# A change to a kernel

A Trainium2 kernel in raw Bass. Each change is traced through the code before it is run; then its result is given, and at the end why.

## The reference

~~~python
import numpy as np
import jax
import jax.numpy as jnp
def _softmax(x, axis=-1):
    return jax.nn.softmax(x, axis=axis)
def _gelu(x):
    return jax.nn.gelu(x, approximate=True)
def _silu(x):
    return jax.nn.silu(x)
def _sigmoid(x):
    return jax.nn.sigmoid(x)
def _layernorm(x, axis=-1, eps=1e-05):
    m = jnp.mean(x, axis=axis, keepdims=True)
    v = jnp.var(x, axis=axis, keepdims=True)
    return (x - m) / jnp.sqrt(v + eps)
def _scatter_add(tgt, idx, src, axis=0):
    return tgt.at[idx].add(src)
def _segment_sum(src, seg, n):
    return jax.ops.segment_sum(src, seg, n)
kernel_name = 'mk_seq_preln_d1_jaxref_r8_251525'
def setup_inputs(seed: int=0):
    np.random.seed(seed)
    _w = jnp.asarray
    def _L0_attn_setup():
        import jax, jax.numpy as jnp
        import numpy as np
        B, S, IN_DIM, D_MODEL, NUM_HEADS = (4, 256, 128, 128, 16)
        HEAD_DIM = D_MODEL // NUM_HEADS
        CAUSAL = True
        NEG = -9000000000000000.0
        def _xavier(key, shape):
            fan_out, fan_in = shape
            limit = (6.0 / (fan_in + fan_out)) ** 0.5
            return jax.random.uniform(key, shape, jnp.float32, -limit, limit)
        key = jax.random.key(seed)
        ks = jax.random.split(key, 5)
        x = jax.random.normal(ks[0], (B, S, IN_DIM), jnp.float32)
        Wq = _xavier(ks[1], (D_MODEL, IN_DIM))
        Wk = _xavier(ks[2], (D_MODEL, IN_DIM))
        Wv = _xavier(ks[3], (D_MODEL, IN_DIM))
        Wo = _xavier(ks[4], (D_MODEL, D_MODEL))
        bq = jnp.zeros((D_MODEL,), jnp.float32)
        bk = jnp.zeros((D_MODEL,), jnp.float32)
        bv = jnp.zeros((D_MODEL,), jnp.float32)
        bo = jnp.zeros((D_MODEL,), jnp.float32)
        return {'x': x, 'Wq': Wq, 'bq': bq, 'Wk': Wk, 'bk': bk, 'Wv': Wv, 'bv': bv, 'Wo': Wo, 'bo': bo}
    _L0_attn_in = _L0_attn_setup()
    def _L0_ffn_setup():
        import jax, jax.numpy as jnp
        import numpy as np
        B, S, H, I, E = (2, 512, 128, 64, 8)
        key = jax.random.key(seed)
        ks = jax.random.split(key, 5)
        scale_h = 1.0 / np.sqrt(H)
        scale_i = 1.0 / np.sqrt(I)
        return {'hidden_states': jax.random.normal(ks[0], (B, S, H), dtype=jnp.float32), 'gate_w': jax.random.normal(ks[1], (E, H), dtype=jnp.float32) * scale_h, 'w_gate': jax.random.normal(ks[2], (E, I, H), dtype=jnp.float32) * scale_h, 'w_up': jax.random.normal(ks[3], (E, I, H), dtype=jnp.float32) * scale_h, 'w_down': jax.random.normal(ks[4], (E, H, I), dtype=jnp.float32) * scale_i}
    _L0_ffn_in = _L0_ffn_setup()
    _d = {'L0_attn_x': _L0_attn_in['x'], 'L0_attn_Wq': _L0_attn_in['Wq'], 'L0_attn_bq': _L0_attn_in['bq'], 'L0_attn_Wk': _L0_attn_in['Wk'], 'L0_attn_bk': _L0_attn_in['bk'], 'L0_attn_Wv': _L0_attn_in['Wv'], 'L0_attn_bv': _L0_attn_in['bv'], 'L0_attn_Wo': _L0_attn_in['Wo'], 'L0_attn_bo': _L0_attn_in['bo'], 'L0_ffn_gate_w': _L0_ffn_in['gate_w'], 'L0_ffn_w_gate': _L0_ffn_in['w_gate'], 'L0_ffn_w_up': _L0_ffn_in['w_up'], 'L0_ffn_w_down': _L0_ffn_in['w_down']}
    _x0 = _d['L0_attn_x']
    _d['L0_attn_x'] = jax.random.normal(jax.random.fold_in(jax.random.key(seed), 1), (4, 1024, 128), dtype=_x0.dtype)
    del _x0
    return _d
def reference(L0_attn_x, L0_attn_Wq, L0_attn_bq, L0_attn_Wk, L0_attn_bk, L0_attn_Wv, L0_attn_bv, L0_attn_Wo, L0_attn_bo, L0_ffn_gate_w, L0_ffn_w_gate, L0_ffn_w_up, L0_ffn_w_down):
    def _L0_attn_ref(x, Wq, bq, Wk, bk, Wv, bv, Wo, bo):
        import jax, jax.numpy as jnp
        import numpy as np
        B, S, IN_DIM, D_MODEL, NUM_HEADS = (4, 256, 128, 128, 16)
        HEAD_DIM = D_MODEL // NUM_HEADS
        CAUSAL = True
        NEG = -9000000000000000.0
        def _xavier(key, shape):
            fan_out, fan_in = shape
            limit = (6.0 / (fan_in + fan_out)) ** 0.5
            return jax.random.uniform(key, shape, jnp.float32, -limit, limit)
        batch, seq, _ = x.shape
        q = x @ Wq.T + bq
        k = x @ Wk.T + bk
        v = x @ Wv.T + bv
        def split(t):
            return t.reshape(batch, seq, NUM_HEADS, HEAD_DIM).transpose(0, 2, 1, 3)
        q, k, v = (split(q), split(k), split(v))
        scores = jnp.einsum('bhqd,bhkd->bhqk', q, k) / jnp.sqrt(jnp.float32(HEAD_DIM))
        if CAUSAL:
            mask = jnp.tril(jnp.ones((seq, seq), bool))
            scores = jnp.where(mask, scores, jnp.float32(NEG))
        attn = jax.nn.softmax(scores, axis=-1)
        out = jnp.einsum('bhqk,bhkd->bhqd', attn, v)
        out = out.transpose(0, 2, 1, 3).reshape(batch, seq, D_MODEL)
        return out @ Wo.T + bo
    def _L0_ffn_ref(hidden_states, gate_w, w_gate, w_up, w_down):
        import jax, jax.numpy as jnp
        import numpy as np
        B, S, H, I, E = (2, 512, 128, 64, 8)
        b, s, h = hidden_states.shape
        x = hidden_states.reshape(-1, h)
        logits = x @ gate_w.T
        top_v = jnp.max(logits, axis=-1)
        sel = jnp.argmax(logits, axis=-1)
        rw = jax.nn.sigmoid(top_v)
        out = jnp.zeros_like(x)
        n_exp = gate_w.shape[0]
        for e in range(n_exp):
            mask = (sel == e).astype(x.dtype)
            xs = x * (rw * mask)[:, None]
            g = xs @ w_gate[e].T
            u = xs @ w_up[e].T
            out = out + u * jax.nn.silu(g) @ w_down[e].T
        return out.reshape(b, s, h)
    x = L0_attn_x
    x = x + _L0_attn_ref(_layernorm(x, axis=-1), L0_attn_Wq, L0_attn_bq, L0_attn_Wk, L0_attn_bk, L0_attn_Wv, L0_attn_bv, L0_attn_Wo, L0_attn_bo)
    x = x + _L0_ffn_ref(_layernorm(x, axis=-1), L0_ffn_gate_w, L0_ffn_w_gate, L0_ffn_w_up, L0_ffn_w_down)
    return x
_drawn_inputs = setup_inputs
def setup_inputs(seed=0):
    import zlib
    import numpy as np
    out = dict(_drawn_inputs(seed))
    spreads = {'L0_attn_bq': (0.0, 0.1),
     'L0_attn_bk': (0.0, 0.1),
     'L0_attn_bv': (0.0, 0.1),
     'L0_attn_bo': (0.0, 0.1)}
    factors = {}
    for name, (base, spread) in spreads.items():
        noise = np.random.default_rng([zlib.crc32(name.encode()), seed]).standard_normal(out[name].shape)
        drawn = base * np.exp(spread * noise) if base else spread * noise
        out[name] = jnp.asarray(drawn.astype(out[name].dtype))
    for name, factor in factors.items():
        out[name] = (out[name] * factor).astype(out[name].dtype)
    return out
~~~

## The kernel

This version passes the check below. Parts that the changes do not touch are left out, as marked.

~~~python
import concourse.bass as bass
from concourse import mybir
from contextlib import ExitStack
FP32 = mybir.dt.float32
BF16 = mybir.dt.bfloat16
ALU = mybir.AluOpType
ACT = mybir.ActivationFunctionType
AX = mybir.AxisListType
P = 128
BATCH, SEQ, DIM = 4, 1024, 128
HEADS, HD = 16, 8
EXPERTS, INNER = 8, 64
PAIRS = EXPERTS // 2
HALF = 512
TPH = HALF // P
TILES = BATCH * SEQ // P
STEPS = BATCH * SEQ // HALF
GH = 4
UNITS = BATCH * HEADS // GH
PART_ROWS = ((0, 3), (3, 2), (5, 1))
ROWS = 6 * HD
ROWS_M = ROWS + 3
EPS = 1e-5
SCALE = float(HD) ** -0.5
MASKED = -1e30
SLOTS = [(c, j, max(0, P * j - HALF * c), HALF - max(0, P * j - HALF * c))
         for c in range(2) for j in range(TPH * (c + 1))]
DIAG = [i for i, (c, j, _, _) in enumerate(SLOTS) if j >= TPH * c]
LAST = {c: max(i for i, s in enumerate(SLOTS) if s[0] == c) for c in range(2)}
PIECES = []
# ... lines 31 to 36 left out
ROT = len(PIECES) + 2
FIRST = len(PIECES) + 1
# ... lines 39 to 59 left out
    return out
def uses(order):
# ... lines 62 to 68 stand in the diff
    ctx = ExitStack()
    with ctx:
        def sb(name, shape, dt=FP32):
            return ctx.enter_context(nc.sbuf_tensor(name, shape, dt))
        def sem(name):
            return ctx.enter_context(nc.semaphore(name))
        w_qkv = sb("w_qkv", [P, 3, DIM])
        w_o = sb("w_o", [P, DIM])
        w_gate = sb("w_gate", [P, EXPERTS])
        w_g = sb("w_g", [P, EXPERTS * INNER])
        w_u = sb("w_u", [P, EXPERTS * INNER])
        w_d = sb("w_d", [P, PAIRS, DIM])
        b_qk = sb("b_qk", [P, 2])
        b_v = sb("b_v", [P, 1])
        b_o = sb("b_o", [P, DIM])
# ... lines 84 to 89 stand in the diff
        v_sb = sb("v_sb", [P, UNITS, SEQ // P, GH, HD])
        stats = sb("stats", [P, 2, TPH, 6])
# ... lines 92 to 94 left out
        xn = sb("xn", [P, 2, TPH, DIM])
        xn_t = sb("xn_t", [P, 2, HALF])
        qk = sb("qk", [P, 2, 2, HALF])
        rest = sb("rest", [P, 2, 2, HALF])
# ... lines 99 to 102 left out
        prob = sb("prob", [P, 3, GH, HALF])
# ... lines 104 to 106 left out
        top = sb("top", [P, TPH, GH])
        top_rest = sb("top_rest", [P, 2, TPH, GH])
        top_part = sb("top_part", [P, 2, TPH, 3, GH], BF16)
# ... lines 110 to 122 stand in the diff
        hidden, silu = prob[:, 0, :, :], prob[:, 1, 0:2, :]
# ... lines 124 to 130 stand in the diff
        k_rows_set = sem("k_rows_set")
        const_set = sem("const_set")
# ... lines 133 to 144 left out
        part2_set = pair_of("part2_set")
# ... lines 146 to 153 left out
        exp_done = sem("exp_done")
        diag_done = sem("diag_done")
        values_mm = sem("values_mm")
        sum_set = sem("sum_set")
        sum_out = pair_of("sum_out")
        rot_mm = sem("rot_mm")
        rot_free = sem("rot_free")
        top_set = sem("top_set")
        top_part_set = sem("top_part_set")
# ... lines 163 to 171 stand in the diff
        rstd3 = sem("rstd3")
        xn3 = sem("xn3")
        xn_turned = sem("xn_turned")
        xn_t3 = sem("xn_t3")
# ... lines 176 to 192 stand in the diff
        def hold(eng, s, value):
            eng.wait_ge(s, value)
            if not isinstance(value, int):
                eng.sem_inc(held, 1)
        class Chain:
            def __init__(self, eng, s):
                self.eng, self.s, self.base, self.n = eng, s, 0, 0
            def link(self, ins):
                self.n += 1
                ins.then_inc(self.s, 1)
                hold(self.eng, self.s, self.base + self.n)
        def looped(eng, count, body, per_iteration, chain=None):
            start = chain.n if chain else 0
            with eng.Fori(0, count) as i:
                if chain:
                    chain.base, chain.n = i * per_iteration, start
                body(i)
                if chain:
                    assert chain.n == start + per_iteration, (chain.n, start)
            if chain:
                chain.base, chain.n = 0, start + count * per_iteration
# ... lines 214 to 219 stand in the diff
            return t * (3 * per) + (per * k + more)
        def rot(t, k, r):
            return at(ROT, t, k, FIRST + r)
# ... lines 223 to 226 left out
        def _(sp):
            for s in split_out + sum_out + y_out + [s for k in top_in for s in k]:
                sp.sem_inc(s, 16)
            def load_x(n):
                sp.dma_start(x_sb[:, bass.ds(n * TPH, TPH), :],
                             x_tiles[:, bass.ds(n * TPH, TPH), :]).then_inc(x_in, 16)
            load_x(0)
# ... lines 234 to 239 stand in the diff
            def send_parts(b, h):
                sp.wait_ge(part3_set[h], b + 2)
                sp.dma_start(split[:, :, bass.ds(b * GH, GH), :, :]
# ... lines 243 to 262 left out
            def send_sums(t, k, c):
                sp.wait_ge(sum_set, at(2, t, k, c + 2))
                for g in range(GH):
                    sp.dma_start(sums[bass.ds(at(1, t, k), 1), g, :, c * HALF:(c + 1) * HALF],
                                 sum_sb[32 * g:32 * g + HD + 1, c, :]).then_inc(sum_out[c], 16)
# ... lines 268 to 271 left out
            for h in range(2):
                sp.wait_ge(split_out[h], 32)
            sp.wait_ge(q_rows_set, 1)
            sp.wait_ge(k_rows_set, 1)
            load_rows(0, 0)
            with sp.Fori(1, BATCH) as b:
                for h in range(2):
# ... lines 279 to 286 stand in the diff
                sp.wait_ge(split_out[h], 16 * BATCH + 16)
            sp.wait_ge(rot_free, turn_use(LEAD, 0, 1) + 1)
            send_top(0, 0, 0)
            def step(t, k, load, rows):
                nt, nk = (t, k + 1) if k < 2 else (t + 1, 0)
                lt, lk = (t, k + 2) if k < 1 else (t + 1, k - 1)
                order = FULL if rows else TAIL
                sp.wait_ge(rot_free, rot(t, k, turn_use(order, 1, 0) + 1))
                send_top(t, k, 1)
                if load:
                    sp.wait_ge(scores_mm, at(24, t, k, 1))
                    load_rows(at(1, lt, lk), lk)
                send_sums(t, k, 0)
                if rows:
                    sp.wait_ge(rot_free, rot(t, k, turn_use(order, 0, 1) + 1))
                    send_top(nt, nk, 0)
                send_sums(t, k, 1)
            with sp.Fori(0, LOOPS - 1) as t:
                for k in range(3):
# ... lines 306 to 330 stand in the diff
                    load_attn(t + 1, h)
                    store(t, h)
            for h in range(2):
                store(BATCH - 1, h)
            for h in range(2):
                sp.wait_ge(y_out[h], 16 * BATCH + 16)
        @block.gpsimd
        def _(pool):
            chain = Chain(pool, pool_chain)
            g = nc.gpsimd
            for s in part3_set:
                pool.sem_inc(s, 1)
            chain.link(g.memset(ident[:], 0.0))
            chain.link(g.affine_select(out=ident[:], in_=ident[:], pattern=[[-1, P]], base=0,
                                       channel_multiplier=1, compare_op=ALU.not_equal, fill=1.0))
            g.tensor_copy(ident_b[:], ident[:]).then_inc(const_set, 1)
            g.memset(minus_half[:], -0.5).then_inc(const_set, 1)
            chain.link(g.memset(causal[:], 0.0))
            g.affine_select(out=causal[:, HALF - P:], in_=causal[:, HALF - P:], pattern=[[-1, P]], base=0,
                            channel_multiplier=1, compare_op=ALU.is_ge, fill=MASKED).then_inc(const_set, 1)
# ... lines 351 to 361 stand in the diff
            def third(b, h):
                hold(pool, part2_set[h], b + 2)
                g.tensor_tensor(part[:, h, :, 2, :], rest[:, h, :, :], part[:, h, :, 1, :],
# ... lines 365 to 392 left out
            pool.wait_ge(rot_free, 16)
            split_top(0)
            def add_bo(i):
                for j in range(TPH):
# ... lines 397 to 412 stand in the diff
                        hold(pool, rot_free, rot(t, k, r - 2))
                        split_top(0)
                    if e[0] == "scores" and e[1] in DIAG:
                        i, p = e[1], e[2]
                        hold(pool, exp_done, at(24, t, k, 2 + 2 * i + p + 1))
                        blockv = prob[:, i % 3, 2 * p:2 * p + 2, 0:P]
                        g.affine_select(out=blockv, in_=blockv, pattern=[[0, 2], [1, P]], base=0,
                                        channel_multiplier=-1, compare_op=ALU.is_ge,
                                        fill=0.0).then_inc(diag_done, 1)
                        if rows and i == 8 and p == 0:
                            hold(pool, values_mm, at(12, t, k, 3 + 1))
                            copy_v(at(1, nt, nk), nk)
                if rows:
                    hold(pool, top_set, at(1, t, k, 2))
                    split_top(1)
            def three(t):
# ... lines 429 to 459 stand in the diff
            for s in xn_t_set + qk_set + v_set + [sum_set]:
                act.sem_inc(s, 1)
            act.wait_ge(qkv_in, 16 * 5)
            def copy_xn(b, h):
                act.wait_ge(turned[h], b + 2)
                act.wait_ge(v_mm[h], b + 1)
                a.activation(xn_t[:, h, :], ps[:, 4 * h, :], ACT.Copy).then_inc(xn_t_set[h], 1)
            def copy_qkv(b, h):
                act.wait_ge(qk_mm[h], b + 1)
                act.wait_ge(part2_set[h], b + 1)
# ... lines 470 to 476 left out
                last.then_inc(qk_set[h], 1)
                hold(act, v_mm[h], b + 2)
                a.activation(v_sb[:, bass.ds(b * GH, GH), h * TPH:(h + 1) * TPH, :, :]
                             .rearrange("p u j g d -> p u j (g d)"),
                             ps[:, 4 * h + 3, :].rearrange("p (j u f) -> p u j f", j=TPH, u=GH),
                             ACT.Copy).then_inc(v_set[h], 1)
# ... lines 483 to 488 left out
            copy_qkv(BATCH - 1, 0)
# ... lines 490 to 501 stand in the diff
                        act.wait_ge(scores_mm, at(24, t, k, e + 1))
                        if p == 0:
                            act.wait_ge(values_mm, at(12, t, k, i + 1))
# ... lines 505 to 533 stand in the diff
                if more:
                    copy_xn3(n + 1, 1 - h)
                back(n4, 1)
                if more:
                    tanh(n + 1, 1 - h)
# ... lines 539 to 544 stand in the diff
                    steps(t * 8 + 4 * h, t * 2 + (h + 1), h)
            steps(8 * (BATCH - 1), STEPS - 1, 0)
            steps(8 * (BATCH - 1) + 4, STEPS, 1, False)
        @block.vector
# ... lines 549 to 556 stand in the diff
                    last = v.bn_stats(stats[:, h, i, :], src(i))
                chain.link(last)
                for i in range(TPH):
                    last = v.bn_aggr(moments[:, h, i, :], stats[:, h, i, :])
                last.then_inc(done, 1)
            def normalise(src, h, done):
                for i in range(TPH):
                    last = v.tensor_scalar(xn[:, h, i, :], src(i), moments[:, h, i, 0:1], rstd[:, h, i:i + 1],
                                           ALU.subtract, ALU.mult)
                last.then_inc(done, 1)
# ... lines 567 to 575 left out
            def take_parts(b, h):
# ... lines 577 to 581 left out
                v.tensor_copy(part[:, h, :, 1, :], rest[:, h, :, :]).then_inc(part2_set[h], 1)
# ... lines 583 to 588 stand in the diff
                take_parts(t, 0)
# ... lines 590 to 592 left out
            looped(dve, BATCH - 1, phase1, 4, chain)
# ... lines 594 to 600 stand in the diff
                    return v.tensor_tensor_reduce(
                        out=junk[:, bank, 0:cols], in0=ps[:, 5 + bank, 0:cols], in1=causal[:, HALF - cols:],
# ... lines 603 to 605 left out
            def turn(c, bank):
                src = ps[0:12, 5 + bank, :].bitcast(BF16)[:, 0:HALF]
# ... lines 608 to 617 left out
            def step(t, k, rows):
                order = uses(FULL if rows else TAIL)
                kb, tb = (k - 1, t) if k else (2, t - 1)
                for r, e in enumerate(order):
                    if e[0] == "turn" and e[1] == 1:
                        hold(dve, top_in[kb][1], (tb + 1) * 16 + 16)
                    if e[0] == "turn" and e[1] == 0:
                        hold(dve, top_in[k][0], t * 16 + 32)
                    hold(dve, rot_mm, rot(t, k, r + 1))
                    ins = piece(e[1], r % 3) if e[0] == "piece" else turn(e[1], r % 3)
                    ins.then_inc(rot_free, 1)
                if rows:
                    join(rot(t, k, len(order)))
            with dve.Fori(0, LOOPS) as t:
# ... lines 632 to 661 stand in the diff
                    last = v.tensor_scalar(xs[:, h, i, :], xn[:, h, i, :], weight[:, h, i:i + 1], None, ALU.mult)
                last.then_inc(xs_set, 1)
# ... lines 664 to 684 stand in the diff
                if more:
# ... lines 686 to 691 left out
            def two(t):
# ... lines 693 to 698 left out
        def _(pe):
# ... lines 700 to 711 stand in the diff
                turn_tiles(xn[:, h], 4 * h).then_inc(turned[h], 1)
            def project(b, h):
                pe.wait_ge(xn_t_set[h], b + 2)
                pe.wait_ge(qk_set[h], b + 1)
                for side in range(2):
                    last = mm(ps[:, 4 * h + 1 + side, :], w_qkv[:, side, :], xn_t[:, h, :], start=True, stop=True)
                last.then_inc(qk_mm[h], 1)
# ... lines 719 to 722 left out
                last.then_inc(v_mm[h], 1)
# ... lines 724 to 739 left out
            def turn_top(c, bank):
                bank_b = ps[0:12, 5 + bank, :].bitcast(BF16)
                for i in range(TPH):
                    last = nc.tensor.transpose(bank_b[:, i * P:(i + 1) * P],
# ... lines 744 to 746 left out
            for r, e in enumerate(uses(LEAD)):
                if r >= 3:
                    pe.wait_ge(rot_free, r - 2)
                if e[0] == "turn":
                    pe.wait_ge(top_part_set, 1)
# ... lines 752 to 758 stand in the diff
                for e in (FULL if rows else TAIL):
                    if e[0] == "scores":
                        i, p = e[1], e[2]
                        c, j, q0, n = SLOTS[i]
                        x0 = 2 * i + p
                        if p == 0 and j == 0:
                            pe.wait_ge(top_in[k][c], t * 16 + 32)
                        pe.wait_ge(exp_done, at(24, t, k, x0 + 1))
                        for s in range(2):
                            last = mm(ps[:, 2 * (x0 % 2) + s, 0:n],
                                      k_rows[:, k, 2 * p + s, j * P:(j + 1) * P],
                                      q_rows[:, k, 2 * p + s, c * HALF + q0:(c + 1) * HALF],
                                      start=True, stop=True)
                        last.then_inc(scores_mm, 1)
                    elif e[0] == "values":
                        i = e[1]
                        c, j, q0, n = SLOTS[i]
                        if i == 0:
                            pe.wait_ge(v_unit_set, at(1, t, k, 1))
                        if j == 0:
                            pe.wait_ge(sum_set, at(2, t, k, c + 1))
                        if i in DIAG:
                            pe.wait_ge(diag_done, at(2 * len(DIAG), t, k, 2 * DIAG.index(i) + 2))
                        else:
                            pe.wait_ge(exp_done, at(24, t, k, 2 + 2 * i + 2))
                        for g in range(GH):
# ... lines 785 to 790 stand in the diff
                            first_piece = False
                        if e[0] == "turn":
                            pe.wait_ge(top_part_set, at(2, t, k, 2 if e[1] else 3))
                        pe.wait_ge(rot_free, rot(t, k, rot_before(r) + 1))
                        ins = rows_piece(e[1], nk, r % 3) if e[0] == "piece" else turn_top(e[1], r % 3)
                        ins.then_inc(rot_mm, 1)
                        r += 1
            pe.sem_inc(values_mm, 3)
# ... lines 799 to 867 stand in the diff
                for h in range(2):
# ... lines 869 to 880 left out
    rows = EXPERTS * INNER
# ... lines 882 to 897 left out
~~~

## The check

Each version is built for the chip and then run in the instruction-level simulator with its race detector on. The run must end, and the outputs must be finite and agree with the reference within bounds. A version can fail by a data race, a semaphore race, a deadlock, NaN or inf, wrong values, a read of memory that it has not written, or a refusal by the build. The simulator fills memory that was never written with NaN and refuses most reads of bytes that still belong to an earlier tile. The race detector takes semaphore waits and drains, with what follows from them, as order. Queue order serves between TensorE's matmuls and transposes, except in the row-tile case below; on another engine it does not order a compute instruction's write after an earlier compute instruction's read, whatever the distance. It also counts as data races, when nothing orders them, two engines on one PSUM bank and 32-partition quadrant, reads included; two matmuls from different row tiles of one tiling mode into one bank and quadrant; and two Pool instructions in which different Q7 cores both read or both write the same 16 partitions, the cores being counted from each operand's start partition. A wait on an engine's compute instruction covers its earlier compute instructions. Most reads of SBUF or PSUM bytes last written under another tensor's name are refused, padding included.

## Change 1, to the kernel above

~~~diff
--- before.py
+++ after.py
@@ -62,7 +62,6 @@
     return [e for e in order if e[0] in ("piece", "turn")]
 def layer_kernel(nc, x, wq_t, wk_t, wv_t, wo_t, bq, bk, bv, bo, gate_t, wg_t, wu_t, wd_t, out):
     split = nc.dram_tensor("split_parts", (2, 3, UNITS, HD, GH * SEQ), BF16, kind="Internal").ap()
-    inverse = nc.dram_tensor("inverse_sums", (UNITS * GH, SEQ), FP32, kind="Internal").ap()
     sums = nc.dram_tensor("value_sums", (UNITS, GH, HD + 1, SEQ), FP32, kind="Internal").ap()
     x_tiles = x.rearrange("b (n p) f -> p (b n) f", p=P)
     out_tiles = out.rearrange("b (n p) f -> p (b n) f", p=P)
@@ -84,6 +83,7 @@
         ident = sb("ident", [P, P])
         ident_b = sb("ident_b", [P, P], BF16)
         causal = sb("causal", [P, HALF])
+        shut = sb("shut", [EXPERTS, EXPERTS * INNER], BF16)
         ramp = sb("ramp", [P, TPH, EXPERTS])
         minus_half = sb("minus_half", [P, TPH])
         x_sb = sb("x_sb", [P, TILES, DIM])
@@ -110,13 +110,12 @@
         top_rows = sb("top_rows", [12, 2, HALF], BF16)
         sum_sb = sb("sum_sb", [P, 2, HALF])
         numer, denom = qk[:, 0, :, :], qk[:, 1, :, :]
-        attn, gated = rest[:, 0, :, :], rest[:, 1, :, :]
-        sums_all = prob[:, 2, 0, :]
+        attn = rest[:, 0, :, :]
         best = sb("best", [P, 2, TPH])
         hit = sb("hit", [P, 2, TPH, EXPERTS])
         first = sb("first", [P, 2, TPH])
-        chosen = sb("chosen", [P, 2, TPH, EXPERTS], BF16)
-        picked = sb("picked", [P, 2, TPH, EXPERTS * INNER], BF16)
+        refused = sb("refused", [P, 2, TPH, EXPERTS], BF16)
+        refused_t = sb("refused_t", [EXPERTS, HALF], BF16)
         weight = sb("weight", [P, 2, TPH])
         xs = sb("xs", [P, 2, TPH, DIM])
         xs_t = sb("xs_t", [P, 2, HALF])
@@ -124,7 +123,12 @@
         y = sb("y", [P, 2, TPH, DIM])
         ps = ctx.enter_context(nc.psum_tensor("ps", [P, 8, HALF], FP32))
         BANK_V = 4
+        BANK_PROJ, BANK_TURN, BANK_ROUTE, BANK_GATE, BANK_UP, BANK_DOWN = 5, 6, 7, 0, 2, 4
         weights_in = sem("weights_in")
+        bias_in = sem("bias_in")
+        bv_wide_set = sem("bv_wide_set")
+        bias_mm = sem("bias_mm")
+        bias_set = sem("bias_set")
         qkv_in = sem("qkv_in")
         x_in = sem("x_in")
         q_rows_set = sem("q_rows_set")
@@ -163,9 +167,6 @@
         v_unit_set = sem("v_unit_set")
         bo_added = sem("bo_added")
         attn_in = pair_of("attn_in")
-        sums_in = sem("sums_in")
-        inv_set = sem("inv_set")
-        inv_out = sem("inv_out")
         attn_set = sem("attn_set")
         proj_mm = sem("proj_mm")
         moments3 = sem("moments3")
@@ -176,17 +177,16 @@
         logit_mm = sem("logit_mm")
         best_set = sem("best_set")
         tanh_set = sem("tanh_set")
-        chosen_set = sem("chosen_set")
-        picked_set = sem("picked_set")
+        refused_set = sem("refused_set")
+        refused_turned = sem("refused_turned")
+        refused_t_set = sem("refused_t_set")
         xs_set = sem("xs_set")
         xs_turned = sem("xs_turned")
         xs_t_set = sem("xs_t_set")
         gate_mm = sem("gate_mm")
         up_mm = sem("up_mm")
-        pick_mm = sem("pick_mm")
         silu_set = sem("silu_set")
         hidden_set = sem("hidden_set")
-        gated_set = sem("gated_set")
         down_mm = sem("down_mm")
         y_set = sem("y_set")
         y_out = pair_of("y_out")
@@ -214,6 +214,7 @@
         LOOPS = (UNITS - 1) // 3
         FULL = unit_order(True, True)
         LEAD = unit_order(True, False)
+        FRONT = (4, 6, 8)
         TAIL = unit_order(False, True)
         assert len(uses(FULL)) == ROT and len(uses(LEAD)) == FIRST
         def at(per, t, k, more=0):
@@ -234,6 +235,8 @@
             for dst, src in ((w_qkv[:, 0, :], wq_t), (w_qkv[:, 1, :], wk_t), (w_qkv[:, 2, :], wv_t),
                              (b_qk[:, 0:1], bq), (b_qk[:, 1:2], bk)):
                 sp.dma_start(dst, src).then_inc(qkv_in, 16)
+            for dst, src in ((b_v[:], bv), (w_o[:], wo_t), (b_o[:], bo.to_broadcast((P, DIM)))):
+                sp.dma_start(dst, src).then_inc(bias_in, 16)
             with sp.Fori(1, STEPS) as n:
                 sp.wait_ge(x_in, n * 16)
                 load_x(n)
@@ -279,8 +282,7 @@
                     send_parts(b, h)
             sp.wait_ge(k_rows_set, 3)
             load_rows(1, 1)
-            for dst, src in ((b_v[:], bv), (b_o[:], bo.to_broadcast((P, DIM))),
-                             (w_o[:], wo_t), (w_gate[:], gate_t), (w_g[:], wg_t), (w_u[:], wu_t),
+            for dst, src in ((w_gate[:], gate_t), (w_g[:], wg_t), (w_u[:], wu_t),
                              (w_d[:], wd_t.rearrange("(q r) f -> r q f", q=PAIRS))):
                 sp.dma_start(dst, src).then_inc(weights_in, 16)
             for h in range(2):
@@ -306,25 +308,23 @@
                     step(t, k, True, True)
             for k in range(3):
                 step(LOOPS - 1, k, k < 2, True)
+            def load_attn(b, h):
+                tokens = slice(h * HALF, (h + 1) * HALF)
+                units = sums[bass.ds(b * GH, GH), :, :, tokens]
+                sp.dma_start(numer[:, h, :], units[:, :, 0:HD, :].rearrange("u g d t -> (u g) d t")
+                             ).then_inc(attn_in[h], 16)
+                sp.dma_start(denom[:, h, :], units[:, :, HD:HD + 1, :].rearrange("u g d t -> (u g) d t")
+                             .to_broadcast((HEADS, HD, HALF))).then_inc(attn_in[h], 16)
+            for h in range(2):
+                sp.wait_ge(sum_out[h], 64 * GH + 16)
+                load_attn(0, h)
             step(LOOPS, 0, False, False)
             for c in range(2):
                 sp.wait_ge(sum_out[c], 64 * UNITS + 16)
-            sp.dma_start(sums_all, sums[:, :, HD, :].rearrange("u g t -> (u g) t")).then_inc(sums_in, 16)
-            sp.wait_ge(inv_set, 1)
-            sp.dma_start(inverse, sums_all).then_inc(inv_out, 16)
-            sp.wait_ge(inv_out, 16)
-            def load_attn(b, h):
-                tokens = slice(h * HALF, (h + 1) * HALF)
-                sp.dma_start(numer[:, h, :], sums[bass.ds(b * GH, GH), :, 0:HD, tokens]
-                             .rearrange("u g d t -> (u g) d t")).then_inc(attn_in[h], 16)
-                sp.dma_start(denom[:, h, :], inverse[bass.ds(b * HEADS, HEADS), None, tokens]
-                             .to_broadcast((HEADS, HD, HALF))).then_inc(attn_in[h], 16)
             def store(t, h):
                 sp.wait_ge(y_set, t * 2 + (h + 2))
                 sp.dma_start(out_tiles[:, bass.ds(t * (2 * TPH) + h * TPH, TPH), :],
                              y[:, h, :, :]).then_inc(y_out[h], 16)
-            load_attn(0, 0)
-            load_attn(0, 1)
             with sp.Fori(0, BATCH - 1) as t:
                 for h in range(2):
                     sp.wait_ge(attn_set, t * 2 + (h + 1))
@@ -351,11 +351,16 @@
             for e in range(EXPERTS):
                 last = g.memset(ramp[:, :, e:e + 1], float(EXPERTS - e))
             last.then_inc(const_set, 1)
+            chain.link(g.memset(shut[:], MASKED))
+            chain.link(g.affine_select(out=shut[:], in_=shut[:], pattern=[[1, EXPERTS * INNER]], base=0,
+                                       channel_multiplier=-INNER, compare_op=ALU.is_ge, fill=0.0))
+            g.affine_select(out=shut[:], in_=shut[:], pattern=[[-1, EXPERTS * INNER]], base=INNER - 1,
+                            channel_multiplier=INNER, compare_op=ALU.is_ge, fill=0.0).then_inc(const_set, 1)
             g.memset(k_rows[:, 0], -1.0).then_inc(k_rows_set, 1)
             def rsqrt(h, dst_sem):
                 chain.link(g.tensor_scalar(spread[:, h, :], moments[:, h, :, 1], EPS, None, ALU.add))
                 g.tensor_tensor(rstd[:, h, :], spread[:, h, :], minus_half[:], ALU.pow).then_inc(dst_sem, 1)
-            pool.wait_ge(const_set, 4)
+            pool.wait_ge(const_set, 5)
             def rsqrt1(b, h):
                 hold(pool, moments_set[h], b + 1)
                 rsqrt(h, rstd_set[h])
@@ -397,16 +402,18 @@
                     last = g.tensor_tensor(x_sb[:, bass.ds(i * TPH + j, 1), :],
                                            x_sb[:, bass.ds(i * TPH + j, 1), :], b_o[:, None, :], ALU.add)
                 last.then_inc(bo_added, 1)
-            pool.wait_ge(weights_in, 16 * 7)
+            pool.wait_ge(bias_set, 1)
             with pool.Fori(0, STEPS) as i:
                 add_bo(i)
             pool.wait_ge(top_set, 1)
             split_top(1)
-            def step(t, k, rows):
+            def step(t, k, rows, between=None):
                 nt, nk = (t, k + 1) if k < 2 else (t + 1, 0)
                 order = FULL if rows else TAIL
-                r, d = 0, 0
+                r = 0
                 for e in order:
+                    if between and e[0] == "values":
+                        between(e[1])
                     if e[0] in ("piece", "turn"):
                         r += 1
                     if e == ("piece", ENDS[0] + 2):
@@ -429,31 +436,24 @@
                 for k in range(3):
                     step(t, k, True)
             looped(pool, LOOPS, three, 18, chain)
-            step(LOOPS, 0, False)
             def weigh(b, h):
                 hold(pool, attn_in[h], b * 32 + 32)
-                chain.link(g.tensor_tensor(attn[:, h, :], numer[:, h, :], denom[:, h, :], ALU.mult))
-                g.tensor_scalar(attn[:, h, :], attn[:, h, :], b_v[:], None, ALU.add).then_inc(attn_set, 1)
-            def pick(n, h):
-                hold(pool, chosen_set, n)
-                g.tensor_copy(picked[:, h].rearrange("p n (e i) -> p (n e) i", e=EXPERTS),
-                              chosen[:, h].rearrange("p n e -> p (n e)")[:, :, None]
-                              .to_broadcast((P, TPH * EXPERTS, INNER))).then_inc(picked_set, 1)
+                g.tensor_tensor(attn[:, h, :], numer[:, h, :], denom[:, h, :], ALU.mult).then_inc(attn_set, 1)
             def rsqrt3(n, h):
                 hold(pool, moments3, n)
                 rsqrt(h, rstd3)
-            weigh(0, 0)
-            rsqrt3(1, 0)
-            weigh(0, 1)
-            pick(1, 0)
-            rsqrt3(2, 1)
+            def lead_in(i):
+                if i == FRONT[0]:
+                    weigh(0, 0)
+                    weigh(0, 1)
+                    rsqrt3(1, 0)
+                    rsqrt3(2, 1)
+            step(LOOPS, 0, False, lead_in)
             def two(t):
                 for h in range(2):
                     weigh(t + 1, h)
-                    pick(t * 2 + (h + 2), 1 - h)
                     rsqrt3(t * 2 + (h + 3), h)
-            looped(pool, BATCH - 1, two, 4, chain)
-            pick(STEPS, 1)
+            looped(pool, BATCH - 1, two, 2, chain)
         @block.scalar
         def _(act):
             a = nc.scalar
@@ -490,12 +490,11 @@
             copy_xn(BATCH - 1, 1)
             copy_qkv(BATCH - 1, 1)
             act.sem_inc(exp_done, 2)
-            chunk_end = {LAST[0] + 1: 0}
             def take_sums(t, k, c):
                 act.wait_ge(values_mm, at(12, t, k, 3 + LAST[c] + 1))
                 act.wait_ge(sum_out[c], at(64, t, k, 16))
                 a.activation(sum_sb[:, c, :], ps[:, BANK_V, :], ACT.Copy).then_inc(sum_set, 1)
-            def step(t, k):
+            def step(t, k, between=None):
                 for i, (c, j, q0, n) in enumerate(SLOTS):
                     for p in range(2):
                         e = 2 * i + p
@@ -505,29 +504,39 @@
                         a.activation(prob[:, i % 3, 2 * p:2 * p + 2, 0:n],
                                      ps[:, 2 * (e % 2):2 * (e % 2) + 2, 0:n], ACT.Exp,
                                      scale=SCALE).then_inc(exp_done, 1)
-                    if i in chunk_end:
-                        take_sums(t, k, chunk_end[i])
+                    if i == LAST[0] + 1:
+                        take_sums(t, k, 0)
+                    if between:
+                        between(i)
                 take_sums(t, k, 1)
             with act.Fori(0, LOOPS) as t:
                 for k in range(3):
                     step(t, k)
-            step(LOOPS, 0)
             def copy_xn3(n, h):
                 act.wait_ge(xn_turned, n)
-                a.activation(xn_t[:, h, :], ps[:, 1, :], ACT.Copy).then_inc(xn_t3, 1)
+                a.activation(xn_t[:, h, :], ps[:, BANK_TURN, :], ACT.Copy).then_inc(xn_t3, 1)
             def tanh(n, h):
                 act.wait_ge(best_set, n)
                 a.activation(weight[:, h, :], best[:, h, :], ACT.Tanh, scale=0.5).then_inc(tanh_set, 1)
+            def copy_refused(n):
+                act.wait_ge(refused_turned, n)
+                a.activation(refused_t[:], ps[0:EXPERTS, BANK_ROUTE, :].bitcast(BF16)[:, HALF:],
+                             ACT.Copy).then_inc(refused_t_set, 1)
             def copy_xs(n, h):
                 act.wait_ge(xs_turned, n)
-                a.activation(xs_t[:, h, :], ps[:, 1, :], ACT.Copy).then_inc(xs_t_set, 1)
+                a.activation(xs_t[:, h, :], ps[:, BANK_TURN, :], ACT.Copy).then_inc(xs_t_set, 1)
+            def lead_in(i):
+                if i == FRONT[1] + 1:
+                    copy_xn3(1, 0)
+                if i == FRONT[2] + 1:
+                    tanh(1, 0)
+            step(LOOPS, 0, lead_in)
             def back(n4, pr):
                 act.wait_ge(gate_mm, n4 + (pr + 1))
-                act.wait_ge(gated_set, n4 + (pr + 1))
-                a.activation(silu[:, pr % 2, :], ps[:, 2 + pr % 2, :], ACT.Silu).then_inc(silu_set, 1)
+                act.wait_ge(hidden_set, n4 + (pr + 1))
+                a.activation(silu[:, pr % 2, :], ps[:, BANK_GATE + pr % 2, :], ACT.Silu).then_inc(silu_set, 1)
             act.sem_inc(silu_set, 2)
-            copy_xn3(1, 0)
-            tanh(1, 0)
+            copy_refused(1)
             copy_xs(1, 0)
             def steps(n4, n, h, more=True):
                 back(n4, 0)
@@ -539,6 +548,7 @@
                 back(n4, 2)
                 back(n4, 3)
                 if more:
+                    copy_refused(n + 1)
                     copy_xs(n + 1, 1 - h)
             with act.Fori(0, BATCH - 1) as t:
                 for h in range(2):
@@ -549,8 +559,10 @@
         def _(dve):
             chain = Chain(dve, dve_chain)
             v = nc.vector
-            for s in part2_set + [y_set, hidden_set]:
+            for s in part2_set + [y_set]:
                 dve.sem_inc(s, 1)
+            dve.wait_ge(bias_in, 16 * 3)
+            v.tensor_copy(xs[:, 0, 0, :], b_v[:].to_broadcast((P, DIM))).then_inc(bv_wide_set, 1)
             v.memset(q_rows[:].rearrange("p k g t -> p (k g t)").bitcast(FP32), 0.0).then_inc(q_rows_set, 1)
             def count_moments(src, h, done):
                 for i in range(TPH):
@@ -583,6 +595,8 @@
             measure(0, 0)
             measure(0, 1)
             scale(0, 0)
+            dve.wait_ge(bias_mm, 1)
+            v.tensor_tensor(b_o[:], b_o[:], ps[:, 7, 0:DIM], ALU.add).then_inc(bias_set, 1)
             def phase1(t):
                 measure(t + 1, 0)
                 scale(t, 1)
@@ -594,7 +608,7 @@
             scale(BATCH - 1, 1)
             take_parts(BATCH - 1, 0)
             take_parts(BATCH - 1, 1)
-            dve.wait_ge(const_set, 4)
+            dve.wait_ge(const_set, 5)
             def piece(n, bank):
                 qt, head, k0, cols, diag = PIECES[n]
                 if diag:
@@ -632,30 +646,28 @@
                 for k in range(3):
                     step(t, k, True)
             step(LOOPS, 0, False)
-            dve.wait_ge(sums_in, 16)
-            v.reciprocal(sums_all, sums_all).then_inc(inv_set, 1)
             def x1_of(b, h):
                 return x_sb[:, bass.ds(b * (2 * TPH) + h * TPH, TPH), :]
             def residual(n, b, h):
                 hold(dve, bo_added, n)
                 hold(dve, proj_mm, n)
-                chain.link(v.tensor_tensor(x1_of(b, h), ps[:, 0, :].rearrange("p (n f) -> p n f", n=TPH),
+                chain.link(v.tensor_tensor(x1_of(b, h), ps[:, BANK_PROJ, :].rearrange("p (n f) -> p n f", n=TPH),
                                            x1_of(b, h), ALU.add))
                 count_moments(x_of(b, h), h, moments3)
                 hold(dve, rstd3, n)
                 normalise(x_of(b, h), h, xn3)
             def route(n, h):
                 hold(dve, logit_mm, n)
-                logits = ps[:, 7, 0:TPH * EXPERTS].rearrange("p (n e) -> p n e", n=TPH)
+                logits = ps[:, BANK_ROUTE, 0:TPH * EXPERTS].rearrange("p (n e) -> p n e", n=TPH)
                 v.tensor_reduce(best[:, h, :], logits, AX.X, ALU.max).then_inc(best_set, 1)
                 hold(dve, best_set, n)
                 chain.link(v.tensor_tensor(hit[:, h], logits,
                                            best[:, h, :, None].to_broadcast((P, TPH, EXPERTS)), ALU.is_equal))
                 chain.link(v.tensor_tensor(hit[:, h], hit[:, h], ramp[:], ALU.mult))
                 chain.link(v.tensor_reduce(first[:, h, :], hit[:, h], AX.X, ALU.max))
-                v.tensor_tensor(chosen[:, h], hit[:, h],
+                v.tensor_tensor(refused[:, h], hit[:, h],
                                 first[:, h, :, None].to_broadcast((P, TPH, EXPERTS)),
-                                ALU.is_equal).then_inc(chosen_set, 1)
+                                ALU.not_equal).then_inc(refused_set, 1)
                 hold(dve, tanh_set, n)
                 chain.link(v.tensor_scalar(weight[:, h, :], weight[:, h, :], 0.5, 0.5, ALU.mult, ALU.add))
                 for i in range(TPH):
@@ -664,21 +676,17 @@
             def back(n4, pr):
                 hold(dve, up_mm, n4 + (pr + 1))
                 hold(dve, silu_set, n4 + (pr + 3))
-                v.tensor_tensor(gated[:, pr % 2, :], ps[:, 4 + pr % 2, :], silu[:, pr % 2, :],
-                                ALU.mult).then_inc(gated_set, 1)
-                hold(dve, gated_set, n4 + (pr + 3))
-                hold(dve, pick_mm, n4 + (pr + 1))
-                v.tensor_tensor(hidden[:, pr, :], ps[:, 6, :], gated[:, pr % 2, :],
+                v.tensor_tensor(hidden[:, pr, :], ps[:, BANK_UP + pr % 2, :], silu[:, pr % 2, :],
                                 ALU.mult).then_inc(hidden_set, 1)
             def finish(n, b, h):
                 hold(dve, down_mm, n)
                 hold(dve, y_out[h], b * 16 + 16)
-                v.tensor_tensor(y[:, h, :, :], ps[:, 7, :].rearrange("p (n f) -> p n f", n=TPH),
+                v.tensor_tensor(y[:, h, :, :], ps[:, BANK_DOWN, :].rearrange("p (n f) -> p n f", n=TPH),
                                 x1_of(b, h), ALU.add).then_inc(y_set, 1)
-            dve.sem_inc(gated_set, 2)
+            dve.sem_inc(hidden_set, 2)
             residual(1, 0, 0)
+            residual(2, 0, 1)
             route(1, 0)
-            residual(2, 0, 1)
             def steps(n4, n, b, h, nb=None, more=True):
                 back(n4, 0)
                 back(n4, 1)
@@ -700,12 +708,14 @@
             mm = nc.tensor.matmul
             for s in turned + v_mm:
                 pe.sem_inc(s, 1)
-            pe.wait_ge(const_set, 4)
+            pe.wait_ge(const_set, 5)
             pe.wait_ge(qkv_in, 16 * 5)
             def turn_tiles(src, bank):
                 for i in range(TPH):
                     last = nc.tensor.transpose(ps[:, bank, i * P:(i + 1) * P], src[:, i, :], ident[:])
                 return last
+            pe.wait_ge(bv_wide_set, 1)
+            mm(ps[:, 7, 0:DIM], xs[:, 0, 0, :], w_o[:], start=True, stop=True).then_inc(bias_mm, 1)
             def turn1(b, h):
                 pe.wait_ge(xn_set[h], b + 1)
                 pe.wait_ge(xn_t_set[h], b + 1)
@@ -752,7 +762,7 @@
                 bank = (r + 1) % 3
                 ins = rows_piece(e[1], 0, bank) if e[0] == "piece" else turn_top(0, bank)
                 ins.then_inc(rot_mm, 1)
-            def step(t, k, rows):
+            def step(t, k, rows, between=None):
                 nt, nk = (t, k + 1) if k < 2 else (t + 1, 0)
                 r = 0
                 first_piece = True
@@ -785,6 +795,8 @@
                             last = mm(ps[32 * g:32 * g + 32, BANK_V, q0:HALF], v_unit[:, k, j, g, :],
                                       prob[:, i % 3, g, 0:n], start=(j == 0), stop=(i == LAST[c]))
                         last.then_inc(values_mm, 1)
+                        if between:
+                            between(i)
                     else:
                         if e[0] == "piece" and first_piece:
                             pe.wait_ge(rows_in[nk], (nt + 1) * 112)
@@ -799,69 +811,78 @@
             with pe.Fori(0, LOOPS) as t:
                 for k in range(3):
                     step(t, k, True)
-            step(LOOPS, 0, False)
-            pe.wait_ge(sum_set, 2 * UNITS + 1)
-            pe.wait_ge(rot_free, FIRST + ROT * (UNITS - 1) + 1)
-            pe.wait_ge(weights_in, 16 * 7)
             def project3(n, h):
                 pe.wait_ge(attn_set, n)
                 for i in range(TPH):
-                    last = mm(ps[:, 0, i * P:(i + 1) * P], attn[:, h, i * P:(i + 1) * P], w_o[:],
+                    last = mm(ps[:, BANK_PROJ, i * P:(i + 1) * P], attn[:, h, i * P:(i + 1) * P], w_o[:],
                               start=True, stop=True)
                 last.then_inc(proj_mm, 1)
             def turn_xn(n, h):
                 pe.wait_ge(xn3, n)
-                turn_tiles(xn[:, h], 1).then_inc(xn_turned, 1)
-            def logits(n, h, before, bank_used=True):
+                turn_tiles(xn[:, h], BANK_TURN).then_inc(xn_turned, 1)
+            def logits(n, h):
                 pe.wait_ge(xn_t3, n)
-                if bank_used:
-                    pe.wait_ge(y_set, before)
-                for i in range(TPH):
-                    last = mm(ps[:, 7, i * EXPERTS:(i + 1) * EXPERTS], xn_t[:, h, i * P:(i + 1) * P], w_gate[:],
-                              start=True, stop=True)
+                for i in range(TPH):
+                    last = mm(ps[:, BANK_ROUTE, i * EXPERTS:(i + 1) * EXPERTS], xn_t[:, h, i * P:(i + 1) * P],
+                              w_gate[:], start=True, stop=True)
                 last.then_inc(logit_mm, 1)
+            def turn_refused(n, h):
+                pe.wait_ge(refused_set, n)
+                turned_rows = ps[0:EXPERTS, BANK_ROUTE, :].bitcast(BF16)[:, HALF:]
+                for i in range(TPH):
+                    last = nc.tensor.transpose(turned_rows[:, i * P:(i + 1) * P], refused[:, h, i, :], ident_b[:])
+                last.then_inc(refused_turned, 1)
             def turn_xs(n, h):
                 pe.wait_ge(xs_set, n)
-                turn_tiles(xs[:, h], 1).then_inc(xs_turned, 1)
+                turn_tiles(xs[:, h], BANK_TURN).then_inc(xs_turned, 1)
             def back(n, n4, h, pr):
                 if pr == 0:
                     pe.wait_ge(xs_t_set, n)
-                    pe.wait_ge(picked_set, n)
+                    pe.wait_ge(refused_t_set, n)
                 cols = slice(pr * P, (pr + 1) * P)
                 pe.wait_ge(silu_set, n4 + (pr + 1))
-                mm(ps[:, 2 + pr % 2, :], w_g[:, cols], xs_t[:, h, :], start=True, stop=True).then_inc(gate_mm, 1)
-                pe.wait_ge(gated_set, n4 + (pr + 1))
-                mm(ps[:, 4 + pr % 2, :], w_u[:, cols], xs_t[:, h, :], start=True, stop=True).then_inc(up_mm, 1)
+                gate = ps[:, BANK_GATE + pr % 2, :]
+                mm(gate, w_g[:, cols], xs_t[:, h, :], start=True, stop=False)
+                mm(gate, shut[:, cols], refused_t[:], start=False, stop=True).then_inc(gate_mm, 1)
                 pe.wait_ge(hidden_set, n4 + (pr + 1))
-                for i in range(TPH):
-                    last = mm(ps[:, 6, i * P:(i + 1) * P], picked[:, h, i, cols],
-                              ident_b[:], start=True, stop=True)
-                last.then_inc(pick_mm, 1)
+                mm(ps[:, BANK_UP + pr % 2, :], w_u[:, cols], xs_t[:, h, :], start=True, stop=True
+                   ).then_inc(up_mm, 1)
             def down(n, n4):
-                pe.wait_ge(hidden_set, n4 + (PAIRS + 1))
+                pe.wait_ge(hidden_set, n4 + (PAIRS + 2))
                 pe.wait_ge(y_set, n)
                 for i in range(TPH):
                     for pr in range(PAIRS):
-                        last = mm(ps[:, 7, i * P:(i + 1) * P], hidden[:, pr, i * P:(i + 1) * P], w_d[:, pr, :],
-                                  start=(pr == 0), stop=(pr == PAIRS - 1))
+                        last = mm(ps[:, BANK_DOWN, i * P:(i + 1) * P], hidden[:, pr, i * P:(i + 1) * P],
+                                  w_d[:, pr, :], start=(pr == 0), stop=(pr == PAIRS - 1))
                 last.then_inc(down_mm, 1)
-            project3(1, 0)
-            turn_xn(1, 0)
-            project3(2, 1)
-            logits(1, 0, 0, False)
+            def lead_in(i):
+                if i == FRONT[0]:
+                    pe.wait_ge(rot_free, FIRST + ROT * (UNITS - 1) + 1)
+                    pe.wait_ge(weights_in, 16 * 4)
+                    project3(1, 0)
+                if i == FRONT[1]:
+                    turn_xn(1, 0)
+                    project3(2, 1)
+                if i == FRONT[2]:
+                    logits(1, 0)
+            step(LOOPS, 0, False, lead_in)
+            turn_refused(1, 0)
             turn_xs(1, 0)
+            pe.wait_ge(exp_done, 24 * UNITS + 2)
+            pe.wait_ge(sum_set, 2 * UNITS + 1)
             def steps(n, n4, h, after=True, more=True):
                 back(n, n4, h, 0)
                 if more:
                     turn_xn(n + 1, 1 - h)
                 back(n, n4, h, 1)
                 if more:
-                    logits(n + 1, 1 - h, n)
+                    logits(n + 1, 1 - h)
                 back(n, n4, h, 2)
                 back(n, n4, h, 3)
                 if after:
                     project3(n + 2, h)
                 if more:
+                    turn_refused(n + 1, 1 - h)
                     turn_xs(n + 1, 1 - h)
                 down(n, n4)
             with pe.Fori(0, BATCH - 1) as t:
~~~

### Trace

1. The diff, in order.
- The DRAM tensor `inverse` goes.
- `shut` [8, 512] bf16 is added. `sums_all`, `gated`, `chosen` and `picked` go; `refused` and `refused_t` come in.
- Banks are named: PROJ 5, TURN 6, ROUTE 7, GATE 0 and 1, UP 2 and 3, DOWN 4.
- Semaphores `bias_in`, `bv_wide_set`, `bias_mm`, `bias_set` and `refused_*` are added. `sums_in`, `inv_set`, `inv_out`, `picked_set`, `pick_mm` and `gated_set` go.
- SP loads `b_v`, `w_o` and `b_o` early. `load_attn` reads only `sums`, and for batch 0 runs before the last unit.
- Pool builds `shut`, loses `pick` and the bias add in `weigh`, and weighs inside the tail unit.
- Pool, ACT and PE get `between` hooks placed by `FRONT = (4, 6, 8)`, ACT's one slot after 6 and 8; ACT gains `copy_refused`.
- DVE folds `b_v` into `b_o` and loses `v.reciprocal`. `route` writes `refused`; `back` has one multiply.
- PE gets the bias matmul, the `shut` matmul in the gate group and `turn_refused`.

2. Bias fold. `v.tensor_copy(xs[:, 0, 0, :], b_v[:].to_broadcast((P, DIM)))` gives column copies of b_v, and the matmul with `w_o` puts b_v times Wo transposed on every row of bank 7. DVE waits `bias_in` 48, so all three loads landed; PE has `bv_wide_set` 1. Could phase 1's use of bank 7 (4*1+3) overwrite it? That projection needs `xn_t_set[1]` at 2, hence `turned[1]`, hence `scale(0, 1)`, which stands in `phase1(0)` after the DVE read of bank 7. Closed. `add_bo` waits `bias_set` 1. Because softmax rows sum to one, moving b_v past Wo is algebraically right.

3. `shut`. The first select keeps i - 64e >= 0, the second 64e + 63 - i >= 0, so row e holds -1e30 in its 64 columns and zero elsewhere. `const_set` gets five increments: `ident_b`, `minus_half`, `causal`, `ramp`, `shut`; the waits ask 5. `refused` is 1 where `hit` differs from `first`, so the gate of each unchosen expert gets -1e30. Silu of it is zero in the limit, and the product with a finite up value vanishes. The gate group is `start=True, stop=False`, then `start=False, stop=True`, on one whole bank with no other group between: it accumulates.

4. Bank 7 shared by logits and turned flags. Logits fill fp32 columns 0..31; the flags start at bf16 element 512, byte 1024, and take 1024 bytes, ending at 2048. The PSUM page of the Trainium skill says a 2-byte transpose clears the bank's written bits and overwrites; nothing accumulates in that bank, since every logit matmul has `start=True`. `turn_refused` waits `refused_set`, which follows both DVE reads of the logits. The next `logits` comes after `back(n, n4, h, 0)`, which waited `refused_t_set` n and `xs_t_set` n. Closed.

5. FFN counters. `hidden_set` and `silu_set` start at 2. For pr = 2, n4 = 0, PE waits silu 3 (silu 0 done, bank 0 free) and hidden 3 (hidden 0 done, bank 2 free). ACT waits hidden 3 before reusing silu slot 0. `down` waits n4 + 6, four hidden tiles. The next step's `up_mm` follows `down` on PE, so DVE may overwrite `hidden`. `refused_t` is rewritten after `refused_turned`, issued behind all four gates. For the middle step n = 4, n4 = 12, the same differences hold. Closed.

6. Early loads of sums. `sum_out[h]` starts at 16 and gains 64 per unit; 64*4 + 16 = 272 means units 0..3. Could later sends fill the count? `send_sums` waits `sum_set`, and `take_sums` for unit u first waits 64u + 16, so unit 4's sends cannot be issued before 272 is complete. Closed. `(u g)` merges, as u steps four g strides; `d` stays separate, giving 16 x 8 x 512 values for 128 rows.

7. Tail hooks: is there a cycle? Pool before values 4 does both weighs, then `rsqrt3(1, 0)` and `rsqrt3(2, 1)`. The second needs `moments3` 2, hence `project3(2, 1)`, which PE does after values 6. Slots 4..7 are not in `DIAG` (0..3, 8..11), so PE's values 4 to 6 wait for no mask of Pool's; of Pool, `project3(1, 0)` after values 4 needs only `weigh(0, 0)`, which stands before `rsqrt3(2, 1)`. `turn_xn(1, 0)` needs `xn3` 1, which needs only `rsqrt3(1, 0)`. Pool then serves slot 8's mask before values 8, and `logits(1, 0)` follows. DVE does residual 1, residual 2, route 1, which agrees. ACT stops after slot 7 for `xn_turned` 1 and after slot 9 for `best_set` 1. No cycle arises if scores run at most two slots ahead; the body of `unit_order` is left out, so the interleaving itself is not settled.

8. Tail banks. Bank 5 is taken after `rot_free` reaches its last value, 1 + FIRST + ROT*15, if TAIL has the single turn for chunk 1. That turn must precede scores 4, which wait `top_in[k][1]`. Scores use banks 0..3 and values bank 4; the hooks write 5, 6, 7. After the tail, PE waits `exp_done` 24*16 + 2 and `sum_set` 33 before banks 0..4. `project3(2, 1)` reuses bank 5 after `xn3` 1, behind the DVE read. Closed.

9. `attn` reuse: `weigh(1, 0)` overwrites `attn[:, 0]` after `rsqrt3(2, 1)`, so after `proj_mm` 2 through `moments3`. Closed.

10. Removed reciprocal: who now divides by the softmax sum? Before, `sums_all` was loaded from row HD of `sums`, inverted by `v.reciprocal(sums_all, sums_all)`, sent to `inverse`, and broadcast into `denom`; `weigh` multiplied. Now `denom` is filled from `units[:, :, HD:HD + 1, :]`, that is, raw row HD of `sums`. That row is written by `send_sums` from `sum_sb`, and `take_sums` fills `sum_sb` by `ACT.Copy`, with no inversion. The earlier reciprocal proves the row holds the plain sum.

11. `weigh` still reads `g.tensor_tensor(attn[:, h, :], numer[:, h, :], denom[:, h, :], ALU.mult)`. With numerator N and sum S the kernel forms N*S where N/S is wanted, wrong by S squared. No other changed line inverts anything: `project3` uses `attn` directly and `residual` adds it to x. S counts up to 1024 exponentials, so for a token near 500 with S of some hundreds the factor is above 10^4. The only harmless case is S near 1. The values stay finite: N*S of order 10^5 or 10^6 is small for fp32, and the layernorm that follows is finite too. So the run can end, and the output is far off.

12. Weighing. The orderings in steps 2 to 9 close as far as the printed lines go; the tail's interleaving and its single turn rest on left-out code. The missing division happens on every schedule for nearly every token. The forecast is a run that completes with finite but wrong outputs.

Verdict before the run: it gives wrong values (chance of passing: 3 in 100).

### Result

The version gave wrong values.

~~~text
output 0 (4, 1024, 128): relative error 5.765e+02 (under 2e-2 is asked for); farthest at (1, 1012, 18): -7676.388671875 for -1.0020533800125122
~~~

## Trying a fix

Steps 10 and 11 found this. Output 0's relative error of 5.765e+02 against 2e-2, and -7676.388671875 for -1.0020533800125122 at (1, 1012, 18), fit finite products in `weigh`. That line must divide: it alone holds both operands, and `denom` is raw.

~~~diff
--- before.py
+++ after.py
@@ -439,5 +439,5 @@
             def weigh(b, h):
                 hold(pool, attn_in[h], b * 32 + 32)
-                g.tensor_tensor(attn[:, h, :], numer[:, h, :], denom[:, h, :], ALU.mult).then_inc(attn_set, 1)
+                g.tensor_tensor(attn[:, h, :], numer[:, h, :], denom[:, h, :], ALU.divide).then_inc(attn_set, 1)
             def rsqrt3(n, h):
                 hold(pool, moments3, n)
~~~

Each numerator is now divided by the softmax sum that `denom` holds, and the folded bias arrives through `b_o`. Sums of exponentials are positive, so no zero divisor is expected. The operation count, semaphores and the two chain links per iteration stay unchanged. The failing run already ended without a race or hang. What remains is whether the build takes a divide on Pool, and whether the wrong values hid a second error in the routing. Chance of passing: 92 in 100.

The patched version was refused by the build.

~~~text
AssertionError: tensor_tensor on nc.gpsimd: divide with in0 dt.float32, in1 dt.float32 and out dt.float32 has no Pool-engine datapath: with a floating-point out the Pool engine runs only pow, or add, subtract and mult on floating-point inputs (neuron-cc: NCC_IBIR766 "the Pool engine only supports pow/add/subtract/mult for float TensorTensor", or NCC_IXCG966 / NCC_IXCG083 when in0 is a 32- or 64-bit integer); use nc.vector.tensor_tensor
  line 451, in _: step(LOOPS, 0, False, lead_in)
  line 416, in step: between(e[1])
  line 447, in lead_in: weigh(0, 0)
  line 441, in weigh: g.tensor_tensor(attn[:, h, :], numer[:, h, :], denom[:, h, :], ALU.divide).then_inc(attn_set, 1)
~~~

### A second try, on top of the first

The first try's cause stands; its patch fell short. The build refused `divide` as a `tensor_tensor` on `nc.gpsimd`, so nothing ran. The message allows pow, add, subtract and mult for a floating-point out, and names line 441, `weigh`, reached from `lead_in`. The quotient therefore has to be a reciprocal followed by a product. `rsqrt` already runs pow against `minus_half`, so a tile of -1.0 supplies the exponent. The product must wait for the pow, which takes one `chain.link`. Each pass of `two` then has two links from `weigh` and two from `rsqrt3`, so its count goes from 2 to 4. Using the vector engine instead, as the message suggests, would need new waits in the tail unit. The new tile's memset stands before that of `minus_half`, whose `const_set` increment Pool waits for.

~~~diff
--- before.py
+++ after.py
@@ -87,4 +87,5 @@
         ramp = sb("ramp", [P, TPH, EXPERTS])
         minus_half = sb("minus_half", [P, TPH])
+        minus_one = sb("minus_one", [P, 1])
         x_sb = sb("x_sb", [P, TILES, DIM])
         v_sb = sb("v_sb", [P, UNITS, SEQ // P, GH, HD])
@@ -345,4 +346,5 @@
                                        channel_multiplier=1, compare_op=ALU.not_equal, fill=1.0))
             g.tensor_copy(ident_b[:], ident[:]).then_inc(const_set, 1)
+            g.memset(minus_one[:], -1.0)
             g.memset(minus_half[:], -0.5).then_inc(const_set, 1)
             chain.link(g.memset(causal[:], 0.0))
@@ -439,5 +441,7 @@
             def weigh(b, h):
                 hold(pool, attn_in[h], b * 32 + 32)
-                g.tensor_tensor(attn[:, h, :], numer[:, h, :], denom[:, h, :], ALU.divide).then_inc(attn_set, 1)
+                chain.link(g.tensor_tensor(denom[:, h, :], denom[:, h, :],
+                                           minus_one[:].to_broadcast((P, HALF)), ALU.pow))
+                g.tensor_tensor(attn[:, h, :], numer[:, h, :], denom[:, h, :], ALU.mult).then_inc(attn_set, 1)
             def rsqrt3(n, h):
                 hold(pool, moments3, n)
@@ -454,5 +458,5 @@
                     weigh(t + 1, h)
                     rsqrt3(t * 2 + (h + 3), h)
-            looped(pool, BATCH - 1, two, 2, chain)
+            looped(pool, BATCH - 1, two, 4, chain)
         @block.scalar
         def _(act):
~~~

Pow by -1.0 turns each positive sum into its reciprocal, and the unchanged product then gives the weighted mean. The link orders the product after the pow, and the next load of `denom` waits for `attn_set`, behind both. The loop count matches four links. The new risks are the broadcast exponent on Pool and one small tile more in SBUF. A second numerical fault could still hide, but the printed arithmetic shows none. Chance of passing: 88 in 100.

The patched version passed the check.

The pass bears out the missing division as the only fault that the check saw; the patched version was not run on a chip. The patch cures it and keeps the removal of `inverse`, at the cost of a tile, a pow and a link per `weigh`. The first try's "That line must divide" is false, since the patched line still says `ALU.mult`. On DVE, a `v.reciprocal` on `denom`, followed by the product, should serve too with new waits.

## Why change 1 failed

The product of `numer` and `denom` is the softmax-weighted value only while `denom` holds 1/S; that rule comes from the reference's `softmax` and from `weigh`. Before change 1, the reciprocal on DVE inverted the sums before the broadcast.

A second rule, from the build's refusal, limits the form that the division may take on Pool: a `tensor_tensor` there with a floating-point out has no divide.

No simulator rule decides the wrong values, so a chip would compute the same wrong product (not run).

The trace in hindsight. The forecast was right, and by the real cause: steps 10 and 11 decide; step 10 holds, and step 11 holds but for its sizes. Step 7 left the tail's interleaving open because `unit_order` is left out, and step 8 assumed that `TAIL` has a single turn. The failing run reached its output comparison, so the possible hang did not occur; the patched version keeps the hooks at `FRONT` and passed. Step 11's sizes were estimates: its N*S of order 10^5 or 10^6 looks too high, since the farthest output is about 7.7*10^3 in size, but the direction and the finiteness hold.

To carry over. When a change removes a staging pass such as sums, reciprocal and inverse, and points the load at the raw source, check that the consumer's operation still suits what the buffer now holds: here a `mult` that needed 1/S.
